# A change to a kernel

A Trainium2 kernel in raw Bass. Each change is traced through the code before it is run; then its result is given, and at the end why.

## The inputs

The reference program's inputs, by name, type and shape:

~~~text
x: float32 [8, 1024, 64]
adj: float32 [1024, 1024]
L0_gnn_H: float32 [1024, 64]
L0_gnn_W: float32 [64, 64]
L0_gnn_W_ind: float32 [64, 64]
L0_gnn_a_node: float32 [64]
L0_gnn_a_gn: float32 [64]
L0_gnn_a_ge: float32 [64]
L0_gnn_fcW: float32 [64, 128]
L0_gnn_fcb: float32 [128]
L0_gnn_av: float32 [128]
L1_gnn_node_embeddings: float32 [1024, 16]
L1_gnn_Wq: float32 [64, 64]
L1_gnn_bq: float32 [64]
L1_gnn_Wk: float32 [64, 64]
L1_gnn_bk: float32 [64]
L1_gnn_Wv: float32 [64, 64]
L2_gnn_embedding: float32 [1024, 16]
L2_gnn_weight: float32 [16, 3, 64, 64]
L2_gnn_bias: float32 [16, 64]
L3_gnn_net_params: float32 [8192]
~~~

## The kernel

This version passes the check below. Parts that the changes do not touch are left out, as marked.

~~~python
from contextlib import ExitStack
import concourse.bass as bass
from concourse import mybir
F32 = mybir.dt.float32
F32R = mybir.dt.float32r
BF16 = mybir.dt.bfloat16
I32 = mybir.dt.int32
ALU = mybir.AluOpType
ACT = mybir.ActivationFunctionType
AX = mybir.AxisListType
P = 128
B = 8
N = 1024
F = 64
E = 64
NT = N // P
BP = B // 2
BF = B * F
HALF = N // 2
# ... lines 20 to 53 left out
def program(nc, x_nat, x_tr, adj_tr, h_nat, h_tr, consts, weights, w01, w2, emb_bias, out):
    ctx = ExitStack()
    with ctx:
        def sb(name, shape, dt=F32):
            return ctx.enter_context(nc.sbuf_tensor(name, shape, dt))
        stage_sems = []
        def sem(name):
            stage_sems.append(nc.alloc_semaphore(name))
            return stage_sems[-1]
# ... lines 63 to 66 left out
        PS = ctx.enter_context(nc.psum_tensor("PS", [P, 8, 512], F32))
        ADJH = sb("ADJH", [P, NT, N], F32R)
        ADJL = sb("ADJL", [P, NT, N], F32R)
# ... lines 70 to 91 left out
        def tile(t):
            return slice(t * P, (t + 1) * P)
# ... lines 94 to 157 left out
        RAW = arena[:, 3 * SLOT:4 * SLOT].rearrange("p (r n) -> p r n", n=N)
        EX = feature_major(0)
        ET = arena[:, SLOT:2 * SLOT].rearrange("p (t q c) -> p t q c", t=NT, q=BP)
        maskT = arena[:, 4 * SLOT:4 * SLOT + N]
        limT = arena[:, 4 * SLOT + N:4 * SLOT + 2 * N]
        eff = arena[:, 4 * SLOT + 2 * N:4 * SLOT + 2 * N + NT * E]
        P1 = arena[:, 4 * SLOT + 2 * N + NT * E:4 * SLOT + 3 * N].rearrange("p (t e) -> p t e", e=E)
        LOT, HIT = (arena[:, 4 * SLOT + 3 * N + i * NT * (ROUNDS + 1):4 * SLOT + 3 * N + (i + 1) * NT * (ROUNDS + 1)]
                    for i in range(2))
        hN = arena[:, 4 * SLOT + 3 * N:4 * SLOT + 3 * N + NT * E].rearrange("p (t e) -> p t e", e=E)
        limN = arena[:, 4 * SLOT + 3 * N + NT * E:5 * SLOT].rearrange("p (t e) -> p t e", e=E)
# ... lines 169 to 197 left out
        consts_in, weights_in, xT_in, x_in, hT_in, hN_in, one_ready = (
            sem(s) for s in ("consts_in", "weights_in", "xT_in", "x_in", "hT_in", "hN_in", "one_ready"))
        adj_in = [sem(f"adj_in{i}") for i in range(4)]
        adjh_ready, adjl_ready, rest_seen, rest_ready, xwh_ready = (
            sem(s) for s in ("adjh_ready", "adjl_ready", "rest_seen", "rest_ready", "xwh_ready"))
        h_ready, h_out, xw_ready, xw_out = sem("h_ready"), sem("h_out"), sem("xw_ready"), sem("xw_out")
        hT_ready, hT_outA, hT_outD = sem("hT_ready"), sem("hT_outA"), sem("hT_outD")
        mask_ready = sem("mask_ready")
        s_ready, s_copied, s_out, ex_max, ex_done = sem("s_ready"), sem("s_copied"), sem("s_out"), sem("ex_max"), sem("ex_done")
        hg_ready, hg_out = sem("hg_ready"), sem("hg_out")
        ind_ready, ind_scale, ind_out = sem("ind_ready"), sem("ind_scale"), sem("ind_out")
        et_ready, et_outA, et_outD = sem("et_ready"), sem("et_outA"), sem("et_outD")
        rz_ready, agg_ready, agg_out, aex_done, he_ready = (
            sem(s) for s in ("rz_ready", "agg_ready", "agg_out", "aex_done", "he_ready"))
        heT_ready, heT_out, fce_ready, the_done, se_ready, sm_ready, seB_ready, seB_out = (
            sem(s) for s in ("heT_ready", "heT_out", "fce_ready", "the_done", "se_ready", "sm_ready", "seB_ready", "seB_out"))
        zero_set, dstep, degT_ready, kq_ready, first_ready, sl = (
            sem(s) for s in ("zero_set", "dstep", "degT_ready", "kq_ready", "first_ready", "sl"))
        dn = [0]
        with nc.Block() as block:
            @block.sync
            def _(sp):
                for q in range(BP):
                    sp.dma_start(XT[:, q, :], x_tr[q * P:(q + 1) * P, :]).then_inc(xT_in, 16)
                for t in range(NT):
                    if t >= 4:
                        sp.wait_ge(adjl_ready, t - 3)
                    sp.dma_start(RAW[:, t % 4, :], adj_tr[t * P:(t + 1) * P, :]).then_inc(adj_in[t % 4], 16)
# ... lines 226 to 238 left out
            def _(act):
# ... lines 240 to 244 left out
                def split_adj(t):
                    act.wait_ge(adj_in[t % 4], 16 * (t // 4 + 1))
                    act.activation(ADJH[:, t, :], RAW[:, t % 4, :], ACT.Copy).then_inc(adjh_ready, 1)
                for t in range(NT):
                    act.wait_ge(h_ready, t + 1)
                    act.activation(HP[:, t, :], PS[:, (2 * t) % 4, :], ACT.Copy, bias=1.0).then_inc(h_out, 1)
                    act.wait_ge(xw_ready, t + 1)
                    act.activation(XWH[:, t, :], PS[:, (2 * t + 1) % 4, :], ACT.Copy).then_inc(xwh_ready, 1)
                for q in range(BP):
                    act.wait_ge(hT_ready, 2 * q + 1)
                    act.activation(HT[:, q, 0:HALF], PS[:, 4 + (2 * q) % 4, :], ACT.Copy).then_inc(hT_outA, 1)
                    split_adj(q)
                for q in range(BP):
                    for half in range(2):
                        u = 2 * q + half
                        act.wait_ge(s_ready, u + 1)
                        act.activation(EX[:, q, half * HALF:(half + 1) * HALF], PS[:, 4 + u % 4, :],
                                       ACT.Copy).then_inc(s_copied, 1)
# ... lines 263 to 272 left out
                act.activation(HM[:, :, 0:B], PS[:, 0, 0:NT * B].rearrange("p (t b) -> p t b", b=B),
                               ACT.Copy, scale=0.5).then_inc(hg_out, 1)
                def industry_out(t):
                    act.wait_ge(ind_scale, t + 1)
                    act.activation(IND[:, t, :], PS[:, 2 + t % 2, :], ACT.Copy, bias=1.0,
                                   scale=rdg[:, t:t + 1]).then_inc(ind_out, 1)
                for q in range(BP):
                    act.wait_ge(et_ready, q + 1)
                    act.activation(ET[:, 0:4, q, :], PS[:, 4 + 2 * (q % 2), :].rearrange("p (t c) -> p t c", c=P),
                                   ACT.Copy).then_inc(et_outA, 1)
                act.wait_ge(agg_ready, 1)
                act.wait_ge(rz_ready, 1)
                for q in range(BP):
                    for par in range(2):
                        r = slice(64 * par, 64 * par + 64)
                        ins = act.activation(AG[r, q, :], PS[r, 4, q * P + 64 * par:q * P + 64 * par + 64],
                                             ACT.Copy, scale=rZ[r, q:q + 1])
# ... lines 290 to 295 left out
                act.activation(HET[:, :, :], PS[:, 5, 0:2 * P].rearrange("p (a c) -> p a c", c=P),
                               ACT.Copy).then_inc(heT_out, 1)
# ... lines 298 to 304 left out
                act.activation(SEB[:, :, :], PS[:, 5, :].rearrange("p (b e) -> p b e", e=E), ACT.Copy).then_inc(seB_out, 1)
# ... lines 306 to 308 left out
            def _(dve):
# ... lines 310 to 325 left out
                for q in range(BP):
                    dve.wait_ge(hT_ready, 2 * q + 2)
                    dve.tensor_copy(HT[:, q, HALF:N], PS[:, 4 + (2 * q + 1) % 4, :]).then_inc(hT_outD, 1)
# ... lines 329 to 526 left out
        NST = arena[:, 4 * SLOT + 3 * N + BF:4 * SLOT + 3 * N + BF + ROUND].rearrange("p (c n) -> p c n", n=P)
# ... lines 528 to 538 left out
        fold_ready, agh_ready, agl_ready, agn_ready, hph_ready, hpl_ready = (
            sem(s) for s in ("fold_ready", "agh_ready", "agl_ready", "agn_ready", "hph_ready", "hpl_ready"))
        ns_half, ns_ready, r_ready, nt_ready, nst_out, est_ready, sT_ready, self_ready, nsg_ready, selg_ready, small_ready = (
            sem(s) for s in ("ns_half", "ns_ready", "r_ready", "nt_ready", "nst_out", "est_ready", "sT_ready", "self_ready",
                             "nsg_ready", "selg_ready", "small_ready"))
        ts_ready, lg_ready, thh_ready, xc_ready, be_ready, cc_ready, gath_ready, m_ready, z_ready, e_ready, t_ready, w_ready = (
            sem(s) for s in ("ts_ready", "lg_ready", "thh_ready", "xc_ready", "be_ready", "cc_ready", "gath_ready", "m_ready",
                             "z_ready", "e_ready", "t_ready", "w_ready"))
        acc_done, acc_out, rn_ready, g_done = (sem(s) for s in ("acc_done", "acc_out", "rn_ready", "g_done"))
# ... lines 548 to 557 left out
        with nc.Block() as block:
            @block.sync
            def _(sp):
                sp.dma_start(XN.rearrange("p t (b f) -> p t b f", f=F),
                             x_nat.rearrange("(t p) b f -> p t b f", p=P)).then_inc(x_in, 16)
                sp.wait_ge(x_in, 16)
# ... lines 564 to 715 left out
            def _(act):
                first = first_rounds(act)
                def high(t):
                    act.activation(HPH[:, t, :], HP[:, t, :], ACT.Copy).then_inc(hph_ready, 1)
                def edges_out(dst, done):
                    act.activation(dst[:, :, :], PS[:, 6, 0:ROUND].rearrange("p (c n) -> p c n", n=P), ACT.Copy).then_inc(done, 1)
                def nodes_copy():
                    act.activation(NSG[:, :, :], NSF[:, :, :], ACT.Copy).then_inc(nsg_ready, 1)
                def tanh():
                    act.activation(TH[:, :, :], TS[:, :, 0:B], ACT.Tanh).then_inc(thh_ready, 1)
                def sigmoid():
                    act.activation(BE[:, :, :], TH[:, :, :], ACT.Copy, scale=0.5, bias=0.5).then_inc(be_ready, 1)
# ... lines 728 to 730 left out
                act.activation(AGS[:, :], PS[:, 7, :], ACT.Copy).then_inc(agh_ready, 1)
                high(0)
                act.wait_ge(agl_ready, 1)
                act.activation(AGM1[:, :], bits(AGS[:, :]), ACT.Copy, scale=-1.0).then_inc(agn_ready, 1)
# ... lines 735 to 745 left out
                for t in range(NT):
                    with act.Fori(first[t], first[t + 1]) as j:
# ... lines 748 to 752 left out
                        act.activation(NST[:, :, :], PS[:, 6, 0:ROUND].rearrange("p (c n) -> p c n", n=P), ACT.Copy).then_inc(nst_out, 1)
# ... lines 754 to 772 left out
                    act.activation(GN[:, t, :], PS[:, 4, :], ACT.Copy)
                    act.activation(ZS[:, t, :], PS[:, 7, ZN_AT:ZN_AT + B], ACT.Copy).then_inc(acc_out, 1)
# ... lines 775 to 804 left out
        th_diff, gT_r, iT_r, gT_o, iT_o, fc_ready, tn_done, av_done, kap_ready, gx_ready, kap_scaled, ig_scaled, ig_ready = (
            sem(s) for s in ("th_diff", "gT_r", "iT_r", "gT_o", "iT_o", "fc_ready", "tn_done", "av_done", "kap_ready",
                             "gx_ready", "kap_scaled", "ig_scaled", "ig_ready"))
        xr_ready, x1_centredP, x1_centredD, x1_doneP, x1_doneD = (
            sem(s) for s in ("xr_ready", "x1_centredP", "x1_centredD", "x1_doneP", "x1_doneD"))
# ... lines 810 to 812 left out
        with nc.Block() as block:
# ... lines 814 to 866 left out
            def _(act):
                def features_out(q):
                    for ready, dst, bank, done in ((gT_r, q % 2, 0, gT_o), (iT_r, 2 + q % 2, 2, iT_o)):
# ... lines 870 to 872 left out
                        act.activation(FT[:, dst, :], PS[:, bank:bank + 2, :].rearrange("p a c -> p (a c)"), ACT.Copy,
# ... lines 874 to 925 left out
                        turn(b // 2 + 1)
                    if b >= 1:
                        score(b - 1)
                score(B - 1)
        free_semaphores()
        X1T = feature_major(0)
        VH = rounded("VH", 5 * SLOT, [P, NT, BF])
        VL = rounded("VL", 6 * SLOT, [P, NT, BF])
        AV = node_major(1)
        KT = [arena[:, 4 * SLOT + i * N:4 * SLOT + (i + 1) * N] for i in range(2)]
        QT = [arena[:, 4 * SLOT + (2 + i) * N:4 * SLOT + (3 + i) * N] for i in range(2)]
        RING = 4
        EF = [arena[:, at * SLOT + j * N:at * SLOT + (j + 1) * N] for at in (2, 5) for j in range(4)]
        OT = [arena[:, 6 * SLOT + i * N:6 * SLOT + (i + 1) * N] for i in range(2)]
        PAIRS = BP * NT
        SMALLS = [arena[:, 6 * SLOT + 2 * N + i * 2 * PAIRS:6 * SLOT + 2 * N + (i + 1) * 2 * PAIRS].rearrange("p (i a) -> p i a", a=2)
                  for i in range(3)]
        NMX, ZZ, RZ = SMALLS
        AVN = arena[:, 6 * SLOT + 3 * N:6 * SLOT + 3 * N + RING * 2 * F].rearrange("p (r a f) -> p r a f", a=2, f=F)
        xT1_ready, xT1_outA, xT1_outD, v_ready, v_h, v_out, av1_ready, av1_outA, av1_outD = (
            sem(s) for s in ("xT1_ready", "xT1_outA", "xT1_outD", "v_ready", "v_h", "v_out", "av1_ready", "av1_outA", "av1_outD"))
        k_ready, k_out, q_ready, q_out, s1_ready, max_ready, p_ready = (
            sem(s) for s in ("k_ready", "k_out", "q_ready", "q_out", "s1_ready", "max_ready", "p_ready"))
        rz1_ready, avn_ready, pv_done, o_copied, oT_ready, o_out, centred, centredD, x2_done, x2_doneD = (
            sem(s) for s in ("rz1_ready", "avn_ready", "pv_done", "o_copied", "oT_ready", "o_out",
                             "centred", "centredD", "x2_done", "x2_doneD"))
        LAG = 2
        fills = [("K", 0), ("Q", 0)]
        for i in range(PAIRS):
            fills += [("S", 2 * i), ("S", 2 * i + 1)]
            if i % NT == 2 and i // NT + 1 < BP:
                fills.append(("K", i // NT + 1))
            if i % NT == 4 and i // NT + 1 < BP:
                fills.append(("Q", i // NT + 1))
            if i % NT == 3 and i // NT >= 1:
                fills.append(("T", i // NT - 1))
        fills.append(("T", BP - 1))
        def banks(kind, i):
            at = 2 * (fills.index((kind, i)) % 3)
            return PS[:, at:at + 2, :]
# ... lines 966 to 972 stand in the diff
                sp.wait_ge(avn_ready, PAIRS)
                sp.dma_start(EB, emb_bias).then_inc(w_in, 16)
                sp.dma_start(W2F, w2).then_inc(w_in, 16)
                sp.dma_start(W01F, w01).then_inc(w_in, 16)
            @block.tensor
            def _(pe):
                rest = pe.value_load(has_rest[0:1, 0:1], min_val=0, max_val=1)
                for t in range(NT):
                    if t >= 4:
                        pe.wait_ge(xT1_outD if t % 2 else xT1_outA, (t - 4) // 2 + 1)
                    for q in range(BP):
                        ins = pe.transpose(PS[:, t % 4, tile(q)], X1[:, t, tile(q)], ident)
                    ins.then_inc(xT1_ready, 1)
                pe.wait_ge(xT1_outA, 4)
                pe.wait_ge(xT1_outD, 4)
                for t in range(NT):
                    if t >= 2:
                        pe.wait_ge(v_out, t - 1)
                    for q in range(BP):
                        ins = pe.matmul(PS[:, 4 + t % 2, tile(q)], X1T[:, q, tile(t)], wt(W_V, P), start=True, stop=True)
                    ins.then_inc(v_ready, 1)
                for t in range(NT):
                    if t >= 2:
                        pe.wait_ge(av1_outD if t % 2 else av1_outA, t // 2)
                    adjacent(pe, rest, t, PS[:, 6 + t % 2, :], lambda m: VH[:, m, :], lambda m: VL[:, m, :],
                             None if t else (v_h, v_out, 0)).then_inc(av1_ready, 1)
                def banks_free(kind, i):
                    at = fills.index((kind, i))
                    if at >= 3:
                        was, j = fills[at - 3]
                        pe.wait_ge({"K": k_out, "Q": q_out, "S": p_ready, "T": o_out}[was], j + 1)
                def project(kind, q, at, ready):
                    banks_free(kind, q)
                    for half in range(2):
                        ins = pe.matmul(banks(kind, q)[:, half, :], wt(at, P), X1T[:, q, half * HALF:(half + 1) * HALF],
                                        start=True, stop=True)
                    ins.then_inc(ready, 1)
                def scores(i):
                    q, m = i // NT, i % NT
                    if m == 0:
                        pe.wait_ge(k_out, q + 1)
                        pe.wait_ge(q_out, q + 1)
                    for half in range(2):
                        c = slice(half * HALF, (half + 1) * HALF)
                        for par in range(2):
                            if half == 0:
                                banks_free("S", 2 * i + par)
                            r = slice(64 * par, 64 * par + 64)
                            ins = pe.matmul(banks("S", 2 * i + par)[:, half, :], KT[q % 2][r, tile(m)], QT[q % 2][r, c],
                                            start=True, stop=True)
                            if half == 1:
                                ins.then_inc(s1_ready, 1)
                def values(i):
                    q, m = i // NT, i % NT
                    pe.wait_ge(avn_ready, i + 1)
                    if m == 0:
                        if q >= 1:
                            pe.wait_ge(o_copied, q)
                        else:
                            pe.wait_ge(av1_outA, 4)
                            pe.wait_ge(av1_outD, 4)
                    for half in range(2):
                        c = slice(half * HALF, (half + 1) * HALF)
                        for par in range(2):
                            r = slice(64 * par, 64 * par + 64)
                            ins = pe.matmul(PS[r, 6 + half, :], AVN[:, i % RING, par, :], EF[2 * (i % RING) + par][:, c],
                                            start=(m == 0), stop=(m == NT - 1), skip_group_check=True)
                    ins.then_inc(pv_done, 1)
                def turn_back(q):
                    banks_free("T", q)
                    pe.wait_ge(o_copied, q + 1)
                    back = banks("T", q)
                    for t in range(NT):
                        ins = pe.transpose(back[:, t // 4, (t % 4) * P:(t % 4 + 1) * P], OT[q % 2][:, tile(t)], ident)
                    ins.then_inc(oT_ready, 1)
                project("K", 0, W_K, k_ready)
                project("Q", 0, W_Q, q_ready)
                for i in range(PAIRS + LAG):
                    q, m = i // NT, i % NT
                    if i < PAIRS:
                        scores(i)
                        if m == 2 and q + 1 < BP:
                            project("K", q + 1, W_K, k_ready)
                        if m == 4 and q + 1 < BP:
                            project("Q", q + 1, W_Q, q_ready)
                    if i >= LAG:
                        values(i - LAG)
# ... lines 1060 to 1065 stand in the diff
                    act.wait_ge(xT1_ready, t + 1)
                    act.activation(X1T[:, :, tile(t)], PS[:, t % 4, :].rearrange("p (q c) -> p q c", c=P), ACT.Copy).then_inc(xT1_outA, 1)
                for t in range(NT):
                    act.wait_ge(v_ready, t + 1)
                    act.activation(VH[:, t, :], PS[:, 4 + t % 2, :], ACT.Copy).then_inc(v_h, 1)
                for t in range(0, NT, 2):
                    act.wait_ge(av1_ready, t + 1)
                    act.activation(AV[:, t, :], PS[:, 6, :], ACT.Copy).then_inc(av1_outA, 1)
                def projected(kind, q, ready, dst, at, done):
                    act.wait_ge(ready, q + 1)
                    if q >= 2:
                        act.wait_ge(s1_ready, 2 * NT * (q - 1))
                    act.activation(dst[q % 2], banks(kind, q).rearrange("p a c -> p (a c)"), ACT.Identity,
                                   bias=wt(at, 1)).then_inc(done, 1)
                def sums_out(q):
                    act.wait_ge(pv_done, NT * (q + 1))
                    if q >= 2:
                        act.wait_ge(oT_ready, q - 1)
                    act.activation(OT[q % 2], PS[:, 6:8, :].rearrange("p a c -> p (a c)"), ACT.Copy).then_inc(o_copied, 1)
                act.wait_ge(av1_ready, NT)
                projected("K", 0, k_ready, KT, W_BK, k_out)
                projected("Q", 0, q_ready, QT, W_BQ, q_out)
                for i in range(PAIRS):
                    q, m = i // NT, i % NT
                    if m == LAG and q >= 1:
                        sums_out(q - 1)
                    if i >= RING:
                        act.wait_ge(pv_done, i - RING + 1)
                    for par in range(2):
                        act.wait_ge(max_ready, 2 * i + par + 1)
                        act.activation(EF[2 * (i % RING) + par], banks("S", 2 * i + par).rearrange("p a c -> p (a c)"), ACT.Exp,
                                       bias=NMX[:, i, par:par + 1], accum_out=ZZ[:, i, par:par + 1]).then_inc(p_ready, 1)
                    if m == 2 and q + 1 < BP:
                        projected("K", q + 1, k_ready, KT, W_BK, k_out)
# ... lines 1100 to 1105 stand in the diff
                    q, m = i // NT, i % NT
                    if i == 0:
                        pool.wait_ge(av1_outA, 4)
                        pool.wait_ge(av1_outD, 4)
                    pool.wait_ge(rz1_ready, i + 1)
                    if i >= RING:
                        pool.wait_ge(pv_done, i - RING + 1)
                    pool.tensor_tensor(AVN[:, i % RING, :, :], groups(AV[:, m, tile(q)]), spread(RZ[:, i, :]),
                                       ALU.mult).then_inc(avn_ready, 1)
                def apply_norm(q, k):
                    half, x = k % 2, X1[:, (k % 2) * 4:(k % 2) * 4 + 4, tile(q)]
                    centre, scale = norm_apply(pool, x, 2 * NT * q + 8 * half, 4, 2)
                    if k == 0:
                        norm_rstd(pool, 2 * NT, 2 * NT * q, BP + q + 1)
                    if k < 2:
                        pool.wait_ge(ln_var, BP + q + 1)
                        centre().then_inc(centred, 1)
                    else:
                        pool.wait_ge(ln_rstd, BP + q + 1)
                        pool.wait_ge(centred, 2 * q + 1 + (half if q < BP - 1 else 0))
                        scale().then_inc(x2_done, 1)
                for i in range(PAIRS):
                    q, m = i // NT, i % NT
                    scaled_values(i)
                    if q >= 2 and 2 <= m < 6:
                        apply_norm(q - 2, m - 2)
                for k in range(4):
                    apply_norm(BP - 2, k)
                apply_norm(BP - 1, 0)
                apply_norm(BP - 1, 2)
            @block.vector
            def _(dve):
                for t in range(1, NT, 2):
                    dve.wait_ge(xT1_ready, t + 1)
                    dve.tensor_copy(X1T[:, :, tile(t)], PS[:, t % 4, :].rearrange("p (q c) -> p q c", c=P)).then_inc(xT1_outD, 1)
                for t in range(NT):
                    dve.wait_ge(v_h, t + 1)
                    dve.tensor_tensor(VL[:, t, :], PS[:, 4 + t % 2, :], bits(VH[:, t, :]), ALU.subtract).then_inc(v_out, 1)
                for t in range(1, NT, 2):
                    dve.wait_ge(av1_ready, t + 1)
                    dve.tensor_copy(AV[:, t, :], PS[:, 7, :]).then_inc(av1_outD, 1)
# ... lines 1147 to 1159 left out
                    if i < PAIRS:
                        for par in range(2):
                            dve.wait_ge(s1_ready, 2 * i + par + 1)
                            dve.tensor_reduce(NMX[:, i, par:par + 1], banks("S", 2 * i + par), AX.XY, ALU.max,
                                              negate=True).then_inc(max_ready, 1)
                    if i >= 1:
                        dve.wait_ge(p_ready, 2 * i)
                        dve.reciprocal(RZ[:, i - 1, :], ZZ[:, i - 1, :]).then_inc(rz1_ready, 1)
                    if i < PAIRS and q >= 1:
                        if m == 4:
                            residual(q - 1)
                        if m >= 5:
                            statistics(q - 1, m - 5)
                    if q >= 2:
                        if m == 0:
                            statistics(q - 2, 3)
                        if m == 1:
                            norm_pair(q - 2)
                norm_pair(BP - 2)
                residual(BP - 1)
                for part in range(4):
                    statistics(BP - 1, part)
                norm_pair(BP - 1)
                centre, scale = norm_apply(dve, X1[:, 4:8, tile(BP - 1)], 2 * NT * (BP - 1) + 8, 4, 2)
                centre().then_inc(centredD, 1)
                dve.wait_ge(centredD, 1)
                dve.wait_ge(ln_rstd, 2 * BP)
                scale().then_inc(x2_doneD, 1)
        X2 = node_major(3)
        XA = node_major(4)
        X3 = node_major(3)
        XX = sb("XX", [P, B, 2, F])
        ZH = rounded("ZH", 5 * SLOT, [P, NT, BF])
        ZL = rounded("ZL", 6 * SLOT, [P, NT, BF])
        AH = rounded("AH", 0, [P, NT, BF])
        AL = rounded("AL", SLOT, [P, NT, BF])
        GH = rounded("GH", 5 * SLOT, [P, BP, N])
        GL = rounded("GL", 6 * SLOT, [P, BP, N])
        WH = rounded("WH", 2 * SLOT, [P, 2, D * F])
        WL = rounded("WL", 2 * SLOT + 2 * D * F, [P, 2, D * F])
        KH = rounded("KH", 0, [P, 2, B, P])
# ... lines 1201 to 1209 stand in the diff
            sem(s) for s in ("kT_ready", "k_h", "k_l", "y_ready", "acc_step", "sy_ready", "yp_step", "x3_sum"))
        shift_ready, x3_done, n_h, n_l = (sem(s) for s in ("shift_ready", "x3_done", "n_h", "n_l"))
        xx_ready = sem("xx_ready")
        DH = 8
        DV = 5
        DA = DH - DV
        UNITS = 2 * BP
        SYS = 8
        SY = sb("SY", [P, SYS, 2 * F])
        YP = [AGBD[:, :, :].rearrange("p b f -> p (b f)"), sb("YP", [P, BF])[:, :]]
        NORMS = [(0, 2), (2, 2), (4, 2), (6, 1), (7, 1)]
        rounds = [(0, None)]
        for t in range(NT):
            rounds += [(t, j) for j in range(4)] + ([(t + 1, None)] if t + 1 < NT else []) + [(t, j) for j in range(4, UNITS)]
        def pair_of_banks(t, j):
            at = 2 * (rounds.index((t, j)) % 4)
            return slice(at, at + 2)
        def unit(t, j):
            return UNITS * t + j
        def yp_steps(n):
            g, i = n // (2 * DA), n % (2 * DA)
            return (2 * DA - 1) * g + max(i, 1)
        with nc.Block() as block:
            @block.gpsimd
            def _(pool):
                pool.wait_ge(w_in, 48)
                pool.tensor_tensor(W01F[0:F, :], W01F[0:F, :], W2F[0:F, :], ALU.subtract).then_inc(w_diff, 1)
                pool.tensor_copy(WH[:, 1, :], W2F).then_inc(wh_ready, 1)
                pool.wait_ge(w_diff, 1)
                pool.tensor_copy(WH[:, 0, :], W01F).then_inc(wh_ready, 1)
                pool.wait_ge(wh_ready, 2)
                for k, w in ((0, W01F), (1, W2F)):
                    pool.tensor_tensor(WL[:, k, :], w, bits(WH[:, k, :]), ALU.subtract).then_inc(wl_ready, 1)
                def init(t):
                    pool.wait_ge(xx_ready, 2 * t + 2)
                    pool.tensor_tensor(groups(X3[:, t, :]), groups(X2[:, t, :]),
                                       BO[:, t:t + 1, :].broadcast_to([P, B, F]), ALU.add).then_inc(x3_init, 1)
                def add_scaled(t, q):
                    acc = YP[t % 2][:, tile(q)]
                    for i in range(1, 2 * DA):
                        n = 2 * DA * (BP * t + q) + i
                        pool.wait_ge(sy_ready, n + 1)
                        if i == 1:
                            if t >= 2:
                                pool.wait_ge(x3_sum, t - 1)
                            ins = pool.tensor_tensor(acc, SY[:, (n - 1) % SYS, :], SY[:, n % SYS, :], ALU.add)
                        else:
                            pool.wait_ge(yp_step, yp_steps(n - 1))
                            ins = pool.tensor_tensor(acc, acc, SY[:, n % SYS, :], ALU.add)
                        ins.then_inc(yp_step, 1)
                def combine(t):
                    pool.wait_ge(acc_step, DV * unit(t + 1, 0))
                    pool.wait_ge(yp_step, yp_steps(2 * DA * BP * (t + 1) - 1))
                    pool.tensor_tensor(X3[:, t, :], X3[:, t, :], YP[t % 2], ALU.add).then_inc(x3_sum, 1)
                def scales(i):
                    first, n = NORMS[i]
                    g = slice(B * first, B * (first + n))
# ... lines 1267 to 1273 stand in the diff
                        add_scaled(t, q)
                        if q == 1:
                            for i, (first, n) in enumerate(NORMS):
                                if first + n == t:
                                    scales(i)
                        if q == 2 and t + 1 < NT:
                            init(t + 1)
                    combine(t)
                scales(len(NORMS) - 1)
            @block.scalar
# ... lines 1284 to 1291 stand in the diff
                    act.wait_ge(a1_out, t + 1)
                    act.activation(AH[:, t, :], XA[:, t, :], ACT.Copy).then_inc(a_h, 1)
                def inputs(t):
                    if t >= 1:
                        act.wait_ge(kT_ready, t)
                    act.activation(XX[:, :, 0, :], groups(X2[:, t, :]), ACT.Copy).then_inc(xx_ready, 1)
                    act.activation(XX[:, :, 1, :], groups(XA[:, t, :]), ACT.Copy).then_inc(xx_ready, 1)
                inputs(0)
                for i in range(2 * BP):
                    act.wait_ge(a2_ready, i + 1)
                    act.activation(GH[:, i // 2, (i % 2) * HALF:(i % 2 + 1) * HALF], PS[:, 2 + i % 2, :], ACT.Copy,
                                   scale=2.0).then_inc(g_h, 1)
                def turned(t):
                    at = pair_of_banks(t, None).start
                    act.wait_ge(kT_ready, t + 1)
                    if t >= 2:
                        act.wait_ge(y_ready, unit(t - 1, 0))
                    for h in range(2):
                        act.activation(KH[:, t % 2, 4 * h:4 * h + 4, :], PS[:, at + h, :].rearrange("p (b c) -> p b c", c=P),
                                       ACT.Copy).then_inc(k_h, 1)
                    if t + 1 < NT:
                        inputs(t + 1)
                def scaled(t, j):
                    u = unit(t, j)
                    act.wait_ge(acc_step, DV * (u + 1))
                    for d in range(DV, DH):
                        n = DA * u + d - DV
                        if n >= SYS:
                            act.wait_ge(yp_step, yp_steps(n - SYS))
                        e = W_EMB + t * D + (j % 2) * DH + d
                        act.activation(groups(SY[:, n % SYS, :]), PS[:, pair_of_banks(t, j), d * F:(d + 1) * F], ACT.Copy,
                                       scale=WT[:, e:e + 1]).then_inc(sy_ready, 1)
                def apply_norm(i, k, n):
                    act.wait_ge(shift_ready, i + 1)
                    for g in range(B * NORMS[i][0] + k, B * NORMS[i][0] + k + n):
                        x = X3[:, g // B, (g % B) * F:(g % B + 1) * F]
                        act.activation(x, x, ACT.Identity, bias=LN_B[:, g:g + 1], scale=LN_Y[:, g:g + 1]).then_inc(x3_done, 1)
                def next_high(t):
                    act.wait_ge(x3_done, B * (t + 1))
                    act.activation(NH[:, t, :], X3[:, t, :], ACT.Copy).then_inc(n_h, 1)
                for t, j in rounds:
                    if j is None:
                        turned(t)
                    else:
                        scaled(t, j)
                        for i in range(3):
                            k = unit(t, j) - (16 * i + 22)
                            if 0 <= k < 8:
                                apply_norm(i, 2 * k, 2)
                            if k in (4, 8):
                                next_high(2 * i + k // 4 - 1)
                apply_norm(3, 0, B)
                next_high(6)
                apply_norm(4, 0, B)
                next_high(7)
            @block.vector
            def _(dve):
                for t in range(NT):
# ... lines 1350 to 1356 stand in the diff
                for i in range(2 * BP):
                    dve.wait_ge(g_h, i + 1)
                    c = slice((i % 2) * HALF, (i % 2 + 1) * HALF)
                    dve.scalar_tensor_tensor(GL[:, i // 2, c], PS[:, 2 + i % 2, :], 2.0, bits(GH[:, i // 2, c]),
                                             ALU.mult, ALU.subtract).then_inc(g_l, 1)
                def low_parts(t):
                    at = pair_of_banks(t, None).start
                    for h in range(2):
                        dve.wait_ge(k_h, 2 * t + h + 1)
                        dve.tensor_tensor(KL[:, t % 2, 4 * h:4 * h + 4, :], PS[:, at + h, :].rearrange("p (b c) -> p b c", c=P),
                                          bits(KH[:, t % 2, 4 * h:4 * h + 4, :]), ALU.subtract).then_inc(k_l, 1)
                def accumulate(t, j):
                    u, q, dh = unit(t, j), j // 2, j % 2
                    acc = groups(X3[:, t, tile(q)])
                    if j == 0:
                        dve.wait_ge(x3_init, t + 1)
                    dve.wait_ge(y_ready, u + 1)
                    for d in range(DV):
                        e = W_EMB + t * D + dh * DH + d
                        if dh or d:
                            dve.wait_ge(acc_step, DV * u + d)
                        dve.scalar_tensor_tensor(acc, PS[:, pair_of_banks(t, j), d * F:(d + 1) * F], WT[:, e:e + 1], acc,
                                                 ALU.mult, ALU.add).then_inc(acc_step, 1)
                def statistics(t):
                    dve.wait_ge(x3_sum, t + 1)
                    norm_stats(dve, lambda i: X3[:, t, (i - B * t) * F:(i - B * t + 1) * F], range(B * t, B * t + B))
                def scales(i):
                    first, n = NORMS[i]
                    norm_scales(dve, B * n, B * first, -0.5)
                def next_low(t):
                    dve.wait_ge(n_h, t + 1)
                    dve.tensor_tensor(NL[:, t, :], X3[:, t, :], bits(NH[:, t, :]), ALU.subtract).then_inc(n_l, 1)
                for t, j in rounds:
                    if j is None:
                        low_parts(t)
                        continue
                    accumulate(t, j)
                    if t >= 1 and j == 1:
                        statistics(t - 1)
                    if j == 2:
                        for i, (first, n) in enumerate(NORMS):
                            if first + n == t:
                                scales(i)
                    for i in range(3):
                        k = unit(t, j) - (16 * i + 22)
                        if k in (6, 9):
                            next_low(2 * i + k // 3 - 2)
                statistics(NT - 1)
                scales(len(NORMS) - 1)
                next_low(6)
                next_low(7)
# ... lines 1408 to 1417 stand in the diff
                    adjacent(pe, rest, t, PS[:, t % 2, :], lambda m: ZH[:, m, :], lambda m: ZL[:, m, :],
                             None if t else (z_h, z_l, 0)).then_inc(a1_ready, 1)
                for i in range(2 * BP):
                    q, c = i // 2, slice((i % 2) * HALF, (i % 2 + 1) * HALF)
                    acc = PS[:, 2 + i % 2, :]
                    if i >= 2:
                        pe.wait_ge(g_l, i - 1)
                    for m in range(NT):
                        if i == 0:
                            pe.wait_ge(a_h, m + 1)
                        pe.matmul(acc, AH[:, m, tile(q)], ADJH[:, m, c], start=(m == 0), stop=False, skip_group_check=True)
                    with pe.If(rest > 0):
                        for m in range(NT):
                            pe.matmul(acc, AH[:, m, tile(q)], ADJL[:, m, c], start=False, stop=False, skip_group_check=True)
                    for m in range(NT):
                        if i == 0:
# ... lines 1434 to 1440 stand in the diff
                    if i < 4:
                        return
                    was_t, was_j = rounds[i - 4]
                    if was_j is None:
                        pe.wait_ge(k_l, 2 * was_t + 2)
                    else:
                        pe.wait_ge(sy_ready, DA * (unit(was_t, was_j) + 1))
                def turn(t):
                    at = pair_of_banks(t, None).start
                    banks_free(t, None)
                    pe.wait_ge(xx_ready, 2 * t + 2)
                    for b in range(B):
                        ins = pe.transpose(PS[:, at + b // 4, tile(b % 4)], XX[:, b, :, :].rearrange("p k f -> p (k f)"), ident)
                    ins.then_inc(kT_ready, 1)
                def products(t, j):
                    q, dh, r = j // 2, j % 2, t % 2
                    at = pair_of_banks(t, j).start
                    c = slice(dh * DH * F, (dh + 1) * DH * F)
                    banks_free(t, j)
                    pe.wait_ge(k_l, 2 * t + q // 2 + 1)
                    for par in range(2):
                        b, acc = 2 * q + par, PS[:, at + par, :]
                        pe.matmul(acc, KH[:, r, b, :], WH[:, 0, c], start=True, stop=False, skip_group_check=True)
                        pe.matmul(acc, KH[:, r, b, :], WL[:, 0, c], start=False, stop=False, skip_group_check=True)
                        pe.matmul(acc, KL[:, r, b, :], WH[:, 0, c], start=False, stop=False, skip_group_check=True)
                    if t == 0 and dh == 0:
                        pe.wait_ge(g_l, 2 * q + 1)
                    if t == 4 and j == 0:
                        pe.wait_ge(g_l, 2 * BP)
                    for g, w in ((GH, WH), (GH, WL), (GL, WH)):
                        for par in range(2):
                            rows = slice(F * par, F * par + F)
                            ins = pe.matmul(PS[:, at + par, :], g[rows, q, tile(t)], w[rows, 1, c],
                                            start=False, stop=(g is GL), skip_group_check=True)
                    ins.then_inc(y_ready, 1)
                for t, j in rounds:
                    if j is None:
                        turn(t)
                    else:
                        products(t, j)
        LT = feature_major(5)
        X4 = node_major(2)
        lt_ready, lt_out, z_r, z1_h, z1_l, z2_out, x4_centredP, x4_centredD, x4_doneP, x4_doneD, stored = (
            sem(s) for s in ("lt_ready", "lt_out", "z_r", "z1_h", "z1_l", "z2_out", "x4_centredP", "x4_centredD",
                             "x4_doneP", "x4_doneD", "stored"))
        NB = 2 * BP
        with nc.Block() as block:
            @block.sync
            def _(sp):
                for b in range(B):
                    sp.wait_ge(x4_doneP, b // 2 + 1)
                    sp.wait_ge(x4_doneD, b // 2 + 1)
                    sp.dma_start(out[b].rearrange("(t p) f -> p t f", p=P), X4[:, :, b * F:(b + 1) * F]).then_inc(stored, 16)
                sp.wait_ge(stored, 16 * B)
# ... lines 1495 to 1533 left out
            def _(act):
                def lt_copy(u):
                    act.wait_ge(lt_ready, 2 * u + 2)
                    act.activation(LT[:, u % 4, :], PS[:, 2 * (u % 2):2 * (u % 2) + 2, :].rearrange("p a c -> p (a c)"),
                                   ACT.Copy).then_inc(lt_out, 1)
# ... lines 1539 to 1576 left out
def kernel(**inputs):
# ... lines 1578 to 1619 left out
    arrays = {
        "in_x_nat": np.ascontiguousarray(a["x"].transpose(1, 0, 2)),
        "in_x_tr": np.ascontiguousarray(a["x"].transpose(0, 2, 1)).reshape(B * F, N),
# ... lines 1623 to 1633 left out
    out = nc.dram_tensor("out_0", (B, N, F), F32, kind="ExternalOutput").ap()
# ... lines 1635 to 1637 left out
~~~

## The check

Each version is built for the chip and then run in the instruction-level simulator with its race detector on. The run must end, and the outputs must be finite and agree with the reference within bounds. A version can fail by a data race, a semaphore race, a deadlock, NaN or inf, wrong values, a read of memory that it has not written, or a refusal by the build. The simulator fills memory that was never written with NaN and refuses most reads of bytes that still belong to an earlier tile.

## Change 1, to the kernel above

~~~diff
--- before.py
+++ after.py
@@ -966,7 +966,8 @@
         W01F = arena[:, SLOT:SLOT + D * F]
         W2F = arena[:, SLOT + D * F:SLOT + 2 * D * F]
         EB = arena[0:D, SLOT + 2 * D * F:SLOT + 2 * D * F + N + F]
-        w_in = sem("w_in")
+        BO = sb("BO", [P, NT, F])
+        w_in, bo_ready, bo_out = (sem(s) for s in ("w_in", "bo_ready", "bo_out"))
         with nc.Block() as block:
             @block.sync
             def _(sp):
@@ -1060,6 +1061,11 @@
                     if i < PAIRS and m == 3 and q >= 1:
                         turn_back(q - 1)
                 turn_back(BP - 1)
+                pe.wait_ge(w_in, 16)
+                pe.wait_ge(o_copied, BP)
+                for t in range(NT):
+                    ins = pe.matmul(PS[:, 7, t * F:(t + 1) * F], EB[:, tile(t)], EB[:, N:N + F], start=True, stop=True)
+                ins.then_inc(bo_ready, 1)
             @block.scalar
             def _(act):
                 for t in range(0, NT, 2):
@@ -1100,6 +1106,8 @@
                     if m == 4 and q + 1 < BP:
                         projected("Q", q + 1, q_ready, QT, W_BQ, q_out)
                 sums_out(BP - 1)
+                act.wait_ge(bo_ready, 1)
+                act.activation(BO[:, :, :], PS[:, 7, :].rearrange("p (t f) -> p t f", f=F), ACT.Copy).then_inc(bo_out, 1)
             @block.gpsimd
             def _(pool):
                 def scaled_values(i):
@@ -1201,9 +1209,7 @@
         KL = rounded("KL", 2 * B * P, [P, 2, B, P])
         NH = rounded("NH", 4 * SLOT, [P, NT, BF])
         NL = rounded("NL", SLOT, [P, NT, BF])
-        BO = sb("BO", [P, NT, F])[:, :, :]
-        w_diff, wh_ready, wl_ready, bo_ready, bo_out, x3_init = (
-            sem(s) for s in ("w_diff", "wh_ready", "wl_ready", "bo_ready", "bo_out", "x3_init"))
+        w_diff, wh_ready, wl_ready, x3_init = (sem(s) for s in ("w_diff", "wh_ready", "wl_ready", "x3_init"))
         z_h, z_l, a1_ready, a1_out, a_h, a_l, a2_ready, g_h, g_l = (
             sem(s) for s in ("z_h", "z_l", "a1_ready", "a1_out", "a_h", "a_l", "a2_ready", "g_h", "g_l"))
         kT_ready, k_h, k_l, y_ready, acc_step, sy_ready, yp_step, x3_sum = (
@@ -1267,7 +1273,6 @@
                     norm_rstd(pool, B * n, B * first, 2 * BP + i + 1)
                     pool.wait_ge(ln_rstd, 2 * BP + i + 1)
                     pool.tensor_tensor(LN_B[:, g], LN_M[:, g], LN_Y[:, g], ALU.mult).then_inc(shift_ready, 1)
-                pool.wait_ge(bo_out, 1)
                 init(0)
                 for t in range(NT):
                     for q in range(BP):
@@ -1284,8 +1289,6 @@
             def _(act):
                 for t in range(NT):
                     act.activation(ZH[:, t, :], X2[:, t, :], ACT.Copy).then_inc(z_h, 1)
-                act.wait_ge(bo_ready, 1)
-                act.activation(BO[:, :, :], PS[:, 7, :].rearrange("p (t f) -> p t f", f=F), ACT.Copy).then_inc(bo_out, 1)
                 for t in range(NT):
                     act.wait_ge(a1_ready, t + 1)
                     act.activation(XA[:, t, :], PS[:, t % 2, :], ACT.Copy).then_inc(a1_out, 1)
@@ -1350,7 +1353,6 @@
                     dve.wait_ge(z_h, t + 1)
                     dve.tensor_tensor(ZL[:, t, :], X2[:, t, :], bits(ZH[:, t, :]), ALU.subtract).then_inc(z_l, 1)
                 dve.wait_ge(wl_ready, 2)
-                dve.wait_ge(bo_ready, 1)
                 for t in range(NT):
                     dve.wait_ge(a_h, t + 1)
                     dve.tensor_tensor(AL[:, t, :], XA[:, t, :], bits(AH[:, t, :]), ALU.subtract).then_inc(a_l, 1)
@@ -1408,10 +1410,6 @@
             @block.tensor
             def _(pe):
                 rest = pe.value_load(has_rest[0:1, 0:1], min_val=0, max_val=1)
-                pe.wait_ge(w_in, 48)
-                for t in range(NT):
-                    ins = pe.matmul(PS[:, 7, t * F:(t + 1) * F], EB[:, tile(t)], EB[:, N:N + F], start=True, stop=True)
-                ins.then_inc(bo_ready, 1)
                 for t in range(NT):
                     if t >= 2:
                         pe.wait_ge(a1_out, t - 1)
@@ -1434,7 +1432,6 @@
                             pe.wait_ge(a_l, m + 1)
                         ins = pe.matmul(acc, AL[:, m, tile(q)], ADJH[:, m, c], start=False, stop=(m == NT - 1), skip_group_check=True)
                     ins.then_inc(a2_ready, 1)
-                pe.wait_ge(bo_out, 1)
                 pe.wait_ge(wl_ready, 2)
                 def banks_free(t, j):
                     i = rounds.index((t, j))
~~~

### Trace

1. Hunks in order.
 - 966: `BO` is allocated before the attention block; `bo_ready` and `bo_out` are created beside `w_in`.
 - 1060: on `pe`, after `turn_back(BP - 1)`, come waits `w_in` 16 and `o_copied` BP, then eight matmuls from `EB` into bank 7, with `bo_ready` +1.
 - 1100: on `act`, after `sums_out(BP - 1)`, a wait on `bo_ready`, then bank 7 copied into `BO`, with `bo_out` +1.
 - 1201: the old `BO` and both semaphores are removed from the next stage.
 - 1267: `pool` drops its wait on `bo_out`.
 - 1284: `act` drops the copy.
 - 1350: `dve` drops its wait on `bo_ready`.
 - 1408: `pe` drops the wait `w_in` 48 and the matmuls.
 - 1434: `pe` drops its wait on `bo_out`.

2. Names and space. `BO` is `[P, 8, 64]` F32, 2048 bytes per partition, allocated once before and once after through the same `ctx`, so the final total does not grow. Is the dropped `[:, :, :]` a problem? `BO` is used as `BO[:, :, :]` and `BO[:, t:t+1, :].broadcast_to(...)`, both indexed. `XX = sb("XX", ...)` is likewise a bare handle indexed at use. Nothing between the two places frees `w_in` in the printed lines, and the later `pool.wait_ge(w_in, 48)` keeps the same semaphore.

3. Operands of the matmul. `EB` is `arena[0:D, ...]` with D = 2·DH = 16 rows (two halves of DH in the `WT` column `W_EMB + t * D + dh * DH + d`). `EB[:, tile(t)]` is 16 x 128 and `EB[:, N:N + F]` is 16 x 64, both from partition 0. The output is 128 x 64 fp32 at columns 64t. For t = 0 that is columns 0 to 63, for t = 4 it is 256 to 319, and for t = 7 it is 448 to 511: exactly one bank. Each has `start=True`. The Trainium skill's PSUM page says such a start clears status bits over the bank and leaves the data, and no column is accumulated twice, so the eight results survive together.

4. Is bank 7 free then? `values(i)` writes `PS[r, 6 + half, :]` up to i = 31, and `sums_out(3)` reads `PS[:, 6:8, :]` after `pv_done` 32, then raises `o_copied` to 4. The new `pe.wait_ge(o_copied, BP)` waits for 4, so both the last writer and the last reader are finished. `banks(kind, i)` starts at 0, 2 or 4, so the fills stay in banks 0 to 5. The reader on `act` waits for `bo_ready` 1, which is attached to the last matmul, and matmuls complete in order. That access is closed.

5. Can the added waits form a cycle? `w_in` rises after `sp.wait_ge(avn_ready, PAIRS)`; `avn_ready` 32 comes from `scaled_values(31)`, which needs `rz1_ready` 32 and `pv_done` 28. Neither depends on the new matmuls. On `act` the wait on `bo_ready` follows `sums_out(3)`, which is the source of `o_copied` 4. On `pe` `turn_back(3)` already waits for that. No cycle appears.

6. Where do the `EB` bytes lie, and who used them before? They lie in slot 1, after `W01F` and `W2F`; `AV = node_major(1)` is also written in this block, presumably over that slot. The last read of `AV` is the pool multiply that brings `avn_ready` to 32, and the DMAs are issued only after that. So the overwrite is ordered.

7. Now the read of `EB`. The writer and its companions are:
 `sp.dma_start(EB, emb_bias).then_inc(w_in, 16)`
 `sp.dma_start(W2F, w2).then_inc(w_in, 16)`
 `sp.dma_start(W01F, w01).then_inc(w_in, 16)`
 There is no wait between them, so all three are in flight together on one semaphore that runs from 0 to 48. The new reader is `pe.wait_ge(w_in, 16)`. Does 16 mean that `EB` has landed? Only if the `EB` increments come first.

8. Test by hand. The Trainium skill's DMA page says each participating SDMA engine posts its own +1 when its share lands, that any remaining count is written by the sequencer at once, and that completion is not FIFO per issuing engine. With 16 engines used by each, suppose engines 0 to 11 have finished `EB` (12) and four of them have also finished their share of `W2F` (4). Then `w_in` is 16 while engines 12 to 15 still hold rows of `EB`. The wait passes and the matmul reads rows that have not arrived. A count of 16 may equally be made from `W01F`. The same page gives exactly this arithmetic as a hazard for two DMAs sharing a semaphore.

9. Could something else hold `pe` until all three have landed? The neighbouring waits are `o_copied` 4 and, inside `turn_back(3)`, `banks_free("T", 3)`. `o_copied` comes from `act` and does not depend on `w_in`; `banks_free` names only `k_out`, `q_out`, `p_ready` and `o_out`. No printed line in this block orders `EB` except the wait for 16. Being first on the `sp` queue does not make the first 16 increments those of `EB`. The earlier code waited for 48, the full total of the three, which only one set of increments can produce. By contrast the ring `adj_in[t % 4]` gives each in-flight slot its own semaphore. The suspicion stands: partial increments of three DMAs can meet one wait.

10. Removed waits in the next stage. `dve` writes `AL` at slot 1 over `W01F`, `W2F` and `EB`: `wl_ready` 2 still covers the first two, and the `EB` read now ends before `act`'s `bo_ready` wait in the earlier block. `pe` lost `w_in` 48, but its weights come through `WH` and `WL`, with `wl_ready` 2 kept, behind the pool's `w_in` 48. The read of `BO` in `init(0)` lost `bo_out` but still follows the wait for `xx_ready` 2, which `act` raises after its copy into `BO`; what separates the two blocks is not printed, though `act` reads `X2` at the start of the new block with no wait of its own, so the code relies on that boundary for the pool's and `dve`'s writes. The reuse of bank 7 by `products` comes after `pe` has waited for `a1_out`, which `act` raises after its read of bank 7.

11. Weighing. Shapes, banks, space and progress hold. The one fault is `pe.wait_ge(w_in, 16)` against three unordered DMAs with +16 each on the same semaphore. It is present in the structure on every schedule, whether or not the bytes happen to arrive in time, so a detector for ambiguous waits should meet it when `pe` gets there. An unordered read of `EB` against its DMA is the consequence and ranks second; wrong values from stale slot 1 bytes rank third. The forecast is a semaphore race.

Verdict before the run: it fails with a semaphore race (chance of passing: 8 in 100).

### Result

The version failed with a semaphore race.

~~~text
SemaphoreRace: PE (I-5050) waits for semaphore $129 w_in >= 16, which can be met by SP (I-4287) (incremented it to 16) and also by SP (I-4289) (incremented it to 48): on hardware the wait may pass after either.
~~~

## Trying a fix

Steps 7 and 8 found it: PE I-5050 is `pe.wait_ge(w_in, 16)`; SP I-4287, bringing `w_in` to 16, is likely the `EB` load, and I-4289, to 48, the `W01F` load. Only the full total proves `EB` landed; the other printed `w_in` wait already has 48.

~~~diff
--- before.py
+++ after.py
@@ -1062,5 +1062,5 @@
                         turn_back(q - 1)
                 turn_back(BP - 1)
-                pe.wait_ge(w_in, 16)
+                pe.wait_ge(w_in, 48)
                 pe.wait_ge(o_copied, BP)
                 for t in range(NT):
~~~

Three loads add 16 each, so 48 needs every increment and no partial mix can meet the wait; `EB` is then whole before the matmuls. The loads depend only on `avn_ready`, so waiting for the other two adds no cycle. No semaphore or byte is added. The remaining risk is a hidden fault at the block boundary, on which unguarded reads such as that of `X2` rely. Chance of passing: 93 in 100.

The patched version passed the check.

The run confirms that 48 removes the ambiguous wait; the patched version was not run on a chip. The patch cures the fault: `EB` must be whole before `pe` reads it. It also orders more than needed, since the eight matmuls now wait for `W2F` and `W01F`, which they do not read. The `BO` work stays in its new place.

## Why change 1 failed

The Trainium skill's DMA page decides it: when DMAs in flight share a semaphore, early increments of a later one can fill the count meant for an earlier one. Before the change, the removed `pe.wait_ge(w_in, 48)` asked for the whole total. A chip could be harmed too: by that page the matmuls could read `EB` bytes not yet landed (not run).

The trace in hindsight. Steps 7 to 9 decided it; the count in step 8 recounts as 12 + 4 = 16 with four `EB` shares outstanding. The sentence in step 8 that a count of 16 may equally be made from `W01F` holds for part of the count only: with 16 engines for each load, as that step supposes, an engine's `W01F` increment lands after that engine's earlier `EB` write, so 16 increments from `W01F` alone would mean that `EB` is whole. Step 6 rested on a guess about the slot of `AV` ("presumably"), and step 10 on a block boundary that is not printed, as it says; the message speaks to neither. The patched version keeps the new placement of the `BO` matmuls and copy and the dropped `bo_out` waits, so in the simulator the points argued in steps 4, 5, 6 and 10 did not fail.

To carry over. When a wait asks for less than the full total of a semaphore that several DMAs raise, check that every increment it does not count is ordered after the wait or after the increments that it counts. Otherwise wait for the full total, give the DMA a semaphore of its own, or issue the other DMAs only after it has completed.
